# A change to a kernel

A Trainium2 kernel in Tile. Each change is traced through the code before it is run; then its result is given, and at the end why.

## The inputs

From the reference program:

~~~python
kernel_name = 'mk_gnn_resnorm_d2_gnn_r8_4ca959'
~~~

The reference program's inputs, by name, type and shape:

~~~text
x: float32 [1250, 512]
src: int32 [40000]
dst: int32 [40000]
edge_attr_64: float32 [40000, 64]
L0_gnn_ln1_g: float32 [512]
L0_gnn_ln1_b: float32 [512]
L0_gnn_Wl: float32 [512, 512]
L0_gnn_Wr: float32 [512, 512]
L0_gnn_att: float32 [8, 64]
L0_gnn_gat_bias: float32 [512]
L0_gnn_ln2_g: float32 [512]
L0_gnn_ln2_b: float32 [512]
L0_gnn_W1: float32 [512, 2048]
L0_gnn_b1: float32 [2048]
L0_gnn_W2: float32 [2048, 512]
L0_gnn_b2: float32 [512]
L1_gnn_W_e: float32 [64, 512]
L1_gnn_b_e: float32 [512]
L1_gnn_W1: float32 [512, 1024]
L1_gnn_b1: float32 [1024]
L1_gnn_g1: float32 [1024]
L1_gnn_beta1: float32 [1024]
L1_gnn_W2: float32 [1024, 512]
L1_gnn_b2: float32 [512]
L1_gnn_g2: float32 [512]
L1_gnn_beta2: float32 [512]
L1_gnn_eps: float32 []
~~~

## The kernel

This version passes the check below. Parts that the changes do not touch are left out, as marked.

~~~python
from contextlib import ExitStack
import concourse.bass as bass
import concourse.tile as tile
from concourse import mybir
from concourse._compat import with_exitstack
F32 = mybir.dt.float32
BF16 = mybir.dt.bfloat16
I32 = mybir.dt.int32
AF = mybir.ActivationFunctionType
OP = mybir.AluOpType
AX = mybir.AxisListType
PSUM = bass.MemoryType.PSUM
DRAM = bass.MemoryType.DRAM
P = 128
N = 1250
D = 512
HEADS = 8
CH = D // HEADS
E = 40000
ED = 64
FF = 4 * D
KD = D // P
NB = 10
PN = [128] * 9 + [98]
# ... lines 25 to 32 left out
BIG = 1e30
# ... lines 34 to 36 left out
def general_path(ctx, tc, x, src, dst, edge_attr, ln1_g, ln1_b, Wl, Wr, att, gat_bias,
# ... lines 38 to 41 left out
    def after(ins, others, why):
        for o in others:
            tc.add_manual_dep(ins.ins, o.ins.name, sync_dep, reason=why)
    def scatter(table, idx, rows, bound, group, fill):
        s = nc.gpsimd.indirect_dma_start(
            out=table, out_offset=bass.IndirectOffsetOnAxis(ap=idx, axis=0),
            in_=rows, in_offset=None, bounds_check=bound, oob_is_err=False)
        tc.declare_no_dep(s.ins, group=group, reason="rows are unique")
        tc.add_to_no_dep_group(group, s.ins)
        after(s, [fill], "the table is filled first")
        return s
    def gather(rows, table, idx):
        return nc.gpsimd.indirect_dma_start(
            out=rows, out_offset=None, in_=table,
            in_offset=bass.IndirectOffsetOnAxis(ap=idx, axis=0))
    dram = ctx.enter_context(tc.tile_pool(name="dram", bufs=1, space=DRAM))
    xl_t = dram.tile([N, D], F32, name="xl_t")
# ... lines 59 to 62 left out
    xb_t = dram.tile([N, D], F32, name="xb_t")
    agg_t = dram.tile([N, D], F32, name="agg_t")
    aggc_t = dram.tile([NT, D], F32, name="aggc_t")
    const = ctx.enter_context(tc.tile_pool(name="const", bufs=1))
    x_sb = const.tile([P, NB, D], F32, name="x_sb")
    nc.sync.dma_start(x_sb[:, 0:9, :], x[0:1152, :].rearrange("(b p) d -> p b d", p=P))
    nc.sync.dma_start(x_sb[:PN[9], 9, :], x[1152:N, :])
    def row(ap, n, name, pool=const):
        t = pool.tile([P, n], F32, name=name)
        nc.sync.dma_start(t, bass.AP(tensor=ap.tensor, offset=ap.offset, ap=[[0, P], [1, n]]))
        return t
    jp = const.tile([P, P], I32, name="jp")
    nc.gpsimd.iota(jp, pattern=[[1, P]], base=0, channel_multiplier=-1)
    ident = const.tile([P, P], F32, name="ident")
    nc.vector.tensor_scalar(ident, jp, 0.0, None, op0=OP.is_equal)
# ... lines 78 to 87 left out
    ln_eps = const.tile([P, 1], F32, name="ln_eps")
    nc.vector.memset(ln_eps, LN_EPS)
    src_i = const.tile([P, NT], I32, name="src_i")
# ... lines 91 to 93 left out
    first = const.tile([P, 3], F32, name="first")
    att_b = row(att, D, "att_b")
    gatb_b = row(gat_bias, D, "gatb_b")
    ln2g_b = row(ln2_g, D, "ln2g_b")
    ln2b_b = row(ln2_b, D, "ln2b_b")
    b2_b = row(b2, D, "b2_b")
    be_b = row(b_e, D, "be_b")
    eps1 = row(eps, 1, "eps1")
    nc.vector.tensor_scalar(eps1, eps1, 1.0, None, op0=OP.add)
    cols = const.tile([P, 52], F32, name="cols")
    with tc.tile_pool(name="colsp", bufs=1) as cp, tc.tile_pool(name="colsq", bufs=1, space=PSUM) as cq:
        rows = cp.tile([52, P], F32, name="rows")
        at = 0
# ... lines 107 to 109 left out
        pt = cq.tile([P, 52], F32, name="pt")
# ... lines 111 to 114 left out
    def row_stats(pool, mv, b, t):
        st = pool.tile([P, 6], F32, name="st", bufs=3)
        nc.vector.bn_stats(st[:PN[b]], t)
        nc.vector.bn_aggr(mv[:PN[b], b, :], st[:PN[b]])
    def inverse_std(rs, var):
        nc.scalar.activation(rs, var, AF.Sqrt, bias=ln_eps)
        nc.vector.reciprocal(rs, rs)
    with tc.tile_pool(name="fillp", bufs=1) as fp:
# ... lines 123 to 138 left out
        wl = wp.tile([P, KD, D], F32, name="wl")
        nc.sync.dma_start(wl, Wl.rearrange("(k p) d -> p k d", p=P))
        wr = wp.tile([P, KD, D], F32, name="wr")
# ... lines 142 to 144 left out
        sp = s1.enter_context(tc.tile_pool(name="sp", bufs=1))
# ... lines 146 to 195 left out
                    same = sw.tile([EP, EP], BF16, name="same")
# ... lines 197 to 216 left out
        mv = np_.tile([P, NB, 2], F32, name="mv", bufs=1)
# ... lines 218 to 220 left out
        rs = np_.tile([P, NB], F32, name="rs", bufs=1)
# ... lines 222 to 229 left out
            pt = nq.tile([P, KD, P], F32, name="pt1")
            for k in range(KD):
                nc.tensor.transpose(pt[:, k, :pn], h[:pn, k * P:(k + 1) * P], ident[:pn, :pn])
            hT = np_.tile([P, KD, P], F32, name="hT")
            nc.scalar.copy(hT[:, :, :pn], pt[:, :, :pn])
            for w, table in ((wl, xl_t), (wr, xr_t)):
                pm = nq.tile([P, D], F32, name="pm")
                for k in range(KD):
                    nc.tensor.matmul(pm[:pn], hT[:, k, :pn], w[:, k, :], start=(k == 0), stop=(k == KD - 1))
                o = np_.tile([P, D], F32, name="xo", bufs=3)
# ... lines 240 to 244 left out
    w1 = ffw.tile([P, KD, FF], F32, name="w1")
    nc.sync.dma_start(w1, W1.rearrange("(k p) f -> p k f", p=P))
    G = 8
# ... lines 248 to 251 left out
        ep = s2.enter_context(tc.tile_pool(name="ep", bufs=2))
# ... lines 253 to 279 left out
            S = pool.tile([P, 4, P], F32, name="S")
# ... lines 281 to 290 left out
                xr = ep.tile([P, 4, D], F32, name="xr", bufs=3)
# ... lines 292 to 354 left out
    ffx = s23.enter_context(tc.tile_pool(name="ffx", bufs=1))
    w2 = ffx.tile([P, FF // P, D], F32, name="w2")
    nc.sync.dma_start(w2, W2.rearrange("(k p) d -> p k d", p=P))
    x1 = ffx.tile([P, NB, D], F32, name="x1")
    mv = ffx.tile([P, NB, 2], F32, name="mv3")
    nc.vector.memset(mv, 0.0)
    with ExitStack() as s3:
        mp = s3.enter_context(tc.tile_pool(name="mp", bufs=1))
        mw = s3.enter_context(tc.tile_pool(name="mw", bufs=3))
# ... lines 364 to 427 left out
            none = mw.tile([P, 1], F32, name="none")
# ... lines 429 to 437 left out
            den = mw.tile([P, 2, HEADS], F32, name="den")
            nc.vector.tensor_mul(den[:pn, 0, :], w[:pn, 0, :], tb[:pn, D:D + HEADS])
            nc.vector.tensor_mul(den[:pn, 1, :], w[:pn, 1, :], sm[:pn, 0:HEADS])
            rd = mw.tile([P, HEADS], F32, name="rd")
# ... lines 442 to 455 left out
    with ExitStack() as s3:
        mp = s3.enter_context(tc.tile_pool(name="mp2", bufs=1))
        mw = s3.enter_context(tc.tile_pool(name="mw2", bufs=3))
        hp = s3.enter_context(tc.tile_pool(name="hp", bufs=2))
        hq = s3.enter_context(tc.tile_pool(name="hq", bufs=2, space=PSUM))
        rs = mp.tile([P, NB], F32, name="rs3")
        inverse_std(rs, mv[:, :, 1])
        mv2 = mp.tile([P, NB, 2], F32, name="mv4")
        nc.vector.memset(mv2, 0.0)
        for n0, nn in NCH:
# ... lines 466 to 478 left out
            uT = hp.tile([P, FF // P, 512], F32, name="uT", bufs=1)
            for f in range(FF // P):
                pu = hq.tile([P, 512], F32, name="pu", bufs=3)
# ... lines 482 to 488 left out
                py = hq.tile([P, D], F32, name="py")
# ... lines 490 to 499 left out
        for b in range(NB):
# ... lines 501 to 503 left out
            xb = mw.tile([P, D], F32, name="xb")
# ... lines 505 to 507 left out
    vp = ctx.enter_context(tc.tile_pool(name="vp", bufs=1))
# ... lines 509 to 513 left out
    with ExitStack() as s4:
        fp = s4.enter_context(tc.tile_pool(name="fp", bufs=3))
        fq = s4.enter_context(tc.tile_pool(name="fq", bufs=2, space=PSUM))
# ... lines 517 to 519 left out
        for t0 in range(0, NT, 4):
# ... lines 521 to 533 left out
            S = same_dst(fp, fq, t0, n)
            for j in range(n):
                k0 = (j % 2) * ED
# ... lines 537 to 541 left out
            for j in range(n):
                ps = fq.tile([P, D], F32, name="ps5")
# ... lines 544 to 552 left out
    with ExitStack() as s5:
        lp = s5.enter_context(tc.tile_pool(name="lp", bufs=1))
        lw = s5.enter_context(tc.tile_pool(name="lw", bufs=3))
        lq = s5.enter_context(tc.tile_pool(name="lq", bufs=2, space=PSUM))
# ... lines 557 to 560 left out
        hT = lp.tile([P, KD, N], F32, name="hT5")
        agg_read = None
        for b in range(NB):
            pn = PN[b]
            ns = slice(b * P, b * P + pn)
            h = lw.tile([P, D], F32, name="h5")
# ... lines 567 to 578 left out
        def layer(src_t, nk, w, nf, bias, gain, beta, name):
            z = lp.tile([P, nf, N], F32, name=name)
            mv = lp.tile([P, nf, 2], F32, name=name + "mv")
            for f in range(nf):
                st = lw.tile([P, 3, 6], F32, name="st5")
# ... lines 584 to 602 left out
        mv = lp.tile([P, NB, 2], F32, name="mv6")
        nc.vector.memset(mv, 0.0)
        for b in range(NB):
            pn = PN[b]
            pt = lq.tile([P, D], F32, name="pt7", tag="pt6")
            for k in range(KD):
                nc.tensor.transpose(pt[:pn, k * P:(k + 1) * P], z2[:, k, b * P:b * P + pn], ident)
            xv = x_sb[:pn, b, :]
            nc.vector.tensor_add(xv, xv, pt[:pn])
            row_stats(lw, mv, b, xv)
        rs = lp.tile([P, NB], F32, name="rs6")
        inverse_std(rs, mv[:, :, 1])
        for b in range(NB):
            pn = PN[b]
            o = lw.tile([P, D], F32, name="o6")
            nc.vector.tensor_scalar(o[:pn], x_sb[:pn, b, :], mv[:pn, b, 0:1], rs[:pn, b:b + 1],
                                    op0=OP.subtract, op1=OP.mult)
            nc.sync.dma_start(out[b * P:b * P + pn, :], o[:pn])
KB = [56, 40, 37, 35, 33, 32, 31, 29, 27, 25]
# ... lines 622 to 629 stand in the diff
    cut = [k * i // n for i in range(n + 1)]
    return [(a, b - a) for a, b in zip(cut, cut[1:])]
@with_exitstack
def gnn_kernel(ctx, tc, x, src, dst, edge_attr, ln1_g, ln1_b, Wl, Wr, att, gat_bias,
               ln2_g, ln2_b, W1, b1, W2, b2, W_e, b_e, V1, c1, g1, beta1, V2, c2, g2, beta2,
# ... lines 635 to 640 stand in the diff
    def scatter(table, idx, rows, bound, group):
        s = nc.gpsimd.indirect_dma_start(
            out=table, out_offset=bass.IndirectOffsetOnAxis(ap=idx, axis=0),
            in_=rows, in_offset=None, bounds_check=bound, oob_is_err=False)
        tc.declare_no_dep(s.ins, group=group, reason="rows are unique")
        tc.add_to_no_dep_group(group, s.ins)
        return s
    def gather(rows, table, idx):
        return nc.gpsimd.indirect_dma_start(
            out=rows, out_offset=None, in_=table,
            in_offset=bass.IndirectOffsetOnAxis(ap=idx, axis=0))
# ... lines 652 to 657 stand in the diff
        t = pool.tile([P, n], F32, name=name)
        nc.sync.dma_start(t, bass.AP(tensor=ap.tensor, offset=ap.offset, ap=[[0, P], [1, n]]))
        return t
    jp = const.tile([P, P], I32, name="jp")
    nc.gpsimd.iota(jp, pattern=[[1, P]], base=0, channel_multiplier=-1)
    ident = const.tile([P, P], F32, name="ident")
    nc.vector.tensor_scalar(ident, jp, 0.0, None, op0=OP.is_equal)
    ones = const.tile([P, P], F32, name="ones")
    nc.vector.memset(ones, 1.0)
    ln_eps = const.tile([P, 1], F32, name="ln_eps")
    nc.vector.memset(ln_eps, LN_EPS)
    def inverse_std(rs, var):
        nc.scalar.activation(rs, var, AF.Sqrt, bias=ln_eps[:rs.shape[0]])
        nc.vector.reciprocal(rs, rs)
    def row_stats(pool, mv, t):
        st = pool.tile([P, 6], F32, name="st", bufs=3)
        n = t.shape[0]
        nc.vector.bn_stats(st[:n], t)
        nc.vector.bn_aggr(mv, st[:n])
    v_i = const.tile([P, NB], I32, name="v_i")
    v_c = const.tile([P, NB], I32, name="v_c")
    w_i = const.tile([P, NB], I32, name="w_i")
# ... lines 680 to 685 stand in the diff
        d_i = kp.tile([EP, ET], I32, name="d_i")
        nc.sync.dma_start(d_i, dst.rearrange("(p t) -> p t", p=EP))
        d2_i = kp.tile([EP, ET], I32, name="d2_i")
        nc.vector.memset(d2_i, float(1 << 20))
        nc.sync.dma_start(d2_i[0:EP - 1, :], dst[1:1 + (EP - 1) * ET].rearrange("(p t) -> p t", t=ET))
        nc.sync.dma_start(d2_i[EP - 1:EP, 0:ET - 1], dst[None, 1 + (EP - 1) * ET:E])
# ... lines 692 to 706 stand in the diff
            hi_i = hp.tile([EP, ET], I32, name="hi_i")
            nc.vector.tensor_scalar(hi_i, d_i, LOB, None, op0=OP.arith_shift_right)
# ... lines 709 to 719 left out
            pc = kq.tile([HI, LO], F32, name="pc", tag="s")
            for t in range(ET):
                nc.tensor.matmul(pc, oh_hi[:, :, t], oh_lo[:, :, t], start=(t == 0), stop=(t == ET - 1))
# ... lines 723 to 728 stand in the diff
            nc.vector.tensor_copy(cv[:, 1, :], pc)
            base = kp.tile([HI, LO], F32, name="base")
            nc.vector.tensor_tensor_scan(base, cv[:, 1, :], cv[:, 1, :], 0.0, op0=OP.add, op1=OP.max)
            po = kq.tile([HI, 1], F32, name="po", tag="s")
            nc.tensor.matmul(po, upper[:HI, :HI], base[:, LO - 1:LO], start=True, stop=True)
            off = kp.tile([HI, 1], F32, name="off")
            nc.vector.tensor_copy(off, po)
            nc.vector.scalar_tensor_tensor(cv[:, 0, :], base, off, cv[:, 1, :], op0=OP.add, op1=OP.subtract)
# ... lines 737 to 743 stand in the diff
        nc.vector.memset(mv, 0.0)
        for b in range(NB):
# ... lines 746 to 785 stand in the diff
            for j in range(2):
                nc.tensor.matmul(pl[32 * q:32 * q + 32, j, :], cv[:, j, :], hsel[:, q, :], start=True, stop=True)
        rec = kp.tile([P, NB, 4], F32, name="rec")
        nc.vector.memset(rec, 0.0)
        nc.vector.tensor_copy(rec[:, :, 0:2], pl.rearrange("p j b -> p b j"))
        nid = kp.tile([P, NB], F32, name="nid")
# ... lines 792 to 794 left out
        key = kp.tile([P, NB], F32, name="key")
        nc.vector.tensor_scalar(key, rec[:, :, 1], 127.0, 2048.0, op0=OP.min, op1=OP.mult)
        nc.vector.tensor_sub(key, key, nid)
        kd = kp.tile([P, NB, P], F32, name="kd")
        nc.vector.tensor_mul(kd, ident[:, None, :].to_broadcast([P, NB, P]),
                             key[:, :, None].to_broadcast([P, NB, P]))
        pk = kq.tile([P, NB, P], F32, name="pk")
        for b0 in range(0, NB, 4):
            b1_ = min(b0 + 4, NB)
            nc.tensor.matmul(pk[:, b0:b1_, :], ones, kd[:, b0:b1_, :], start=True, stop=True)
        rank = kp.tile([P, NB], F32, name="rank")
        junk = kp.tile([P, NB * P], F32, name="junk")
        for b in range(NB):
            nc.vector.tensor_scalar(junk, pk.rearrange("p b n -> p (b n)"), key[:, b:b + 1], None,
                                    op0=OP.is_gt, op1=OP.add, accum_out=rank[:, b:b + 1])
# ... lines 810 to 815 stand in the diff
        kb = kp.tile([P, NB], F32, name="kb")
        for b in range(NB):
            nc.vector.memset(kb[:, b:b + 1], float(KB[b]))
        first = kp.tile([P, NB], F32, name="first")
        nc.vector.tensor_scalar(first, kb, -1.0, float(E), op0=OP.mult, op1=OP.add)
        nc.vector.tensor_tensor(first, first, so[:, :, 0], op=OP.min)
        nc.vector.tensor_copy(w_i, first)
        nc.vector.tensor_copy(v_i, so[:, :, 2])
        nc.vector.tensor_scalar(v_c, so[:, :, 2], float(N - 1), None, op0=OP.min)
        skip = kp.tile([P, NB], F32, name="skip")
        nc.vector.tensor_sub(skip, so[:, :, 0], first)
        s_n = kp.tile([P, KS], I32, name="s_n")
        src_v = src.rearrange("(e o) -> e o", o=1)
        for b in range(NB):
            gather(s_n[:, KO[b]:KO[b] + KB[b]], src_v, w_i[:, b:b + 1])
# ... lines 831 to 843 left out
        nc.vector.tensor_scalar(src_i, s_f, float(N), None, op0=OP.add)
# ... lines 845 to 854 left out
        nc.vector.tensor_reduce(bad1, pb, axis=AX.X, op=OP.max)
        nc.vector.tensor_scalar(flag, bad1, 1.0, None, op0=OP.min)
        project()
    def short_path():
        with ExitStack() as sa:
            fast = sa.enter_context(tc.tile_pool(name="fast", bufs=1))
            fdram = sa.enter_context(tc.tile_pool(name="fdram", bufs=1, space=DRAM))
            xb_t = fdram.tile([N + 1, D], F32, name="xb_t")
            x_out = fast.tile([P, NB, D], F32, name="x_out")
            be_b = row(b_e, D, "be_b", fast)
            eps1 = row(eps, 1, "eps1", fast)
            nc.vector.tensor_scalar(eps1, eps1, 1.0, None, op0=OP.add)
            with ExitStack() as s1:
                attention(s1, xb_t, x_out, be_b)
            with ExitStack() as s2:
                second(s2, xb_t, x_out, eps1)
# ... lines 871 to 1058 stand in the diff
        nc.sync.dma_start(v1, V1.rearrange("(k p) f -> p k f", p=P))
        v2 = vp.tile([P, 2 * KD, D], F32, name="v2")
        nc.sync.dma_start(v2, V2.rearrange("(k p) d -> p k d", p=P))
# ... lines 1062 to 1065 left out
        hT = vp.tile([P, KD, N], F32, name="hT5")
        z1 = vp.tile([P, 2 * KD, N], F32, name="z1")
        st1 = vp.tile([P, 2 * KD, 3, 6], F32, name="st1")
        lw = s2.enter_context(tc.tile_pool(name="lw2", bufs=2))
        lq = s2.enter_context(tc.tile_pool(name="lq2", bufs=1, space=PSUM))
        def dense(pz, src_t, nk, w, f, i):
            n0, nn = NCH[i]
# ... lines 1073 to 1075 left out
        def first_dense(i):
            n0, nn = NCH[i]
# ... lines 1078 to 1083 left out
        with ExitStack() as s3:
            xp_ = s3.enter_context(tc.tile_pool(name="xsp", bufs=5))
            ep = s3.enter_context(tc.tile_pool(name="ep", bufs=2))
            eq = s3.enter_context(tc.tile_pool(name="eq", bufs=2, space=PSUM))
            hq = s3.enter_context(tc.tile_pool(name="hq", bufs=1, space=PSUM))
# ... lines 1089 to 1110 left out
            def edges(b, at0, cn, eaT, pd):
                for d0 in range(0, cn, 4):
                    dn = min(4, cn - d0)
                    xs = xp_.tile([P, 4, D], F32, name="xs")
                    for j in range(dn):
                        at = at0 + d0 + j
                        gather(xs[:, j, :], xb_t, src_i[:, at:at + 1])
                    for j in range(0, dn, 2):
# ... lines 1119 to 1124 left out
                        xv = xs[:, j:j + m, :]
                        nc.vector.tensor_add(xv, xv, pe[:, :m, :])
# ... lines 1127 to 1133 stand in the diff
                pt = hq.tile([P, KD, P], F32, name="pt6", tag="pt5")
                for k in range(KD):
                    nc.tensor.transpose(pt[:, k, :], h[:, k * P:(k + 1) * P], ident)
                nc.scalar.copy(hT[:, :, b * P:b * P + pn], pt[:, :, :pn])
            units = [(b, e0, en, c0, min(8, en - c0)) for b in range(NB) for e0, en in parts(KB[b], 28)
                     for c0 in range(0, en, 8)]
            work, at = None, 0
            eaT = turn(*units[0])
            for n, (b, e0, en, c0, cn) in enumerate(units):
                if e0 == 0 and c0 == 0:
                    pd = hq.tile([P, 2, D], F32, name="pd")
                    nc.vector.memset(pd, 0.0)
                ahead = turn(*units[n + 1]) if n + 1 < len(units) else None
                for _ in edges(b, KO[b] + e0 + c0, cn, eaT, pd):
                    if work is not None and next(work, 0) == 0:
                        work = None
                eaT = ahead
                if e0 + c0 + cn == KB[b]:
                    finish(b, pd)
                    if b in (3, 7, 9):
                        for _ in work or ():
                            pass
                        work = first_dense(at)
# ... lines 1157 to 1159 left out
        lp = s2.enter_context(tc.tile_pool(name="lp", bufs=1))
# ... lines 1161 to 1177 left out
        st2 = lp.tile([P, KD, 3, 6], F32, name="st2")
# ... lines 1179 to 1190 left out
        def add_back(f):
            for n0, nn in NCH:
                pt = tq.tile([P, 4, P], F32, name="pt7", tag="pz2")
                blocks = range(n0 // P, (n0 + nn + P - 1) // P)
# ... lines 1195 to 1198 left out
                xv = x_out[:, full[0]:full[0] + nb, f * P:(f + 1) * P]
                nc.vector.tensor_add(xv, xv, pt[:, :nb, :])
                for b in blocks:
                    pn = PN[b]
                    if pn < P:
                        xv = x_out[:pn, b, f * P:(f + 1) * P]
# ... lines 1205 to 1211 left out
        mv = lp.tile([P, NB, 2], F32, name="mv6")
# ... lines 1213 to 1215 left out
        rs = lp.tile([P, NB], F32, name="rs6")
# ... lines 1217 to 1226 left out
    args = (x, src, dst, edge_attr, ln1_g, ln1_b, Wl, Wr, att, gat_bias, ln2_g, ln2_b, W1, b1, W2, b2,
# ... lines 1228 to 1237 left out
def kernel(**inputs):
# ... lines 1239 to 1244 left out
    arrays, args = {}, []
    for name in _INS:
# ... lines 1247 to 1250 left out
        args.append(nc.dram_tensor(f"in_{name}_dram", a.shape, _mybir.dt.from_np(a.dtype), kind="ExternalInput").ap())
# ... lines 1252 to 1256 left out
~~~

## The check

Each version is built for the chip and then run in the instruction-level simulator with its race detector on. The run must end, and the outputs must be finite and agree with the reference within bounds. A version can fail by a data race, a semaphore race, a deadlock, NaN or inf, wrong values, a read of memory that it has not written, or a refusal by the build. The simulator fills memory that was never written with NaN and refuses most reads of bytes that still belong to an earlier tile. Tile gives a tile its slot at its first write; tiles of one tag take their slots in the order in which the code first writes them, while other ready work may be reordered; a deadlock over slots is found when the kernel is built.

## Change 1, to the kernel above

~~~diff
--- before.py
+++ after.py
@@ -622,8 +622,11 @@
 KO = [sum(KB[:b]) for b in range(NB)]
 KS = sum(KB)
 NP = NB * P
-XW = D + HEADS
-CN, GB = 4, 7
+CX = CH + 1
+XW = HEADS * CX
+CN, GB = 5, 6
+GN = 20
+ORDER = range(NB - 1, -1, -1)
 NEG = 1e38
 def parts(k, most):
     n = -(-k // most)
@@ -635,6 +638,7 @@
                eps, out):
     nc = tc.nc
     sync_dep = mybir.DependencyInfo(mybir.DependencyClass.Sync, mybir.DependencyReason.DATA)
+    no_sync = mybir.DependencyInfo(mybir.DependencyClass.NoSync, mybir.DependencyReason.DATA)
     def after(ins, others, why):
         for o in others:
             tc.add_manual_dep(ins.ins, o.ins.name, sync_dep, reason=why)
@@ -652,6 +656,7 @@
     dram = ctx.enter_context(tc.tile_pool(name="dram", bufs=1, space=DRAM))
     xl_t = dram.tile([N + 1, XW], F32, name="xl_t")
     hn_t = dram.tile([N, D], F32, name="hn_t")
+    xx_t = dram.tile([N, 2 * D], F32, name="xx_t")
     tab_t = dram.tile([NP, 4], F32, name="tab_t")
     const = ctx.enter_context(tc.tile_pool(name="const", bufs=1))
     def row(ap, n, name, pool=const):
@@ -680,6 +685,7 @@
     src_i = const.tile([P, KS], I32, name="src_i")
     flag = const.tile([1, 1], I32, name="flag")
     cols = const.tile([P, 68], F32, name="cols")
+    ncols = const.tile([P, 2 * KD], F32, name="ncols")
     with ExitStack() as s0:
         kp = s0.enter_context(tc.tile_pool(name="kp", bufs=1))
         kq = s0.enter_context(tc.tile_pool(name="kq", bufs=1, space=PSUM))
@@ -692,15 +698,17 @@
         x_sb = kp.tile([P, NB, D], F32, name="x_sb")
         nc.sync.dma_start(x_sb[:, 0:9, :], x[0:1152, :].rearrange("(b p) d -> p b d", p=P))
         nc.sync.dma_start(x_sb[:PN[9], 9, :], x[1152:N, :])
-        wl = kp.tile([P, KD, XW], F32, name="wl")
+        wl = kp.tile([P, KD, D + HEADS], F32, name="wl")
         nc.sync.dma_start(wl[:, :, 0:D], Wl.rearrange("(k p) d -> p k d", p=P))
-        att_k = row(att, D, "att_k", kp)
+        att_b = row(att, D, "att_b", kp)
         rows = kp.tile([68, P], F32, name="rows")
         at = 0
         for v, n in ((b1, 16), (c1, 8), (g1, 8), (beta1, 8), (c2, 4), (g2, 4), (beta2, 4),
                      (ln1_g, 4), (ln1_b, 4), (ln2_g, 4), (ln2_b, 4)):
             nc.sync.dma_start(rows[at:at + n, :], v.rearrange("(k p) -> k p", p=P))
             at += n
+        gatb_b = row(gat_bias, D, "gatb_b", kp)
+        b2_b = row(b2, D, "b2_b", kp)
         with ExitStack() as s1:
             hp = s1.enter_context(tc.tile_pool(name="hp", bufs=1))
             lo_i = hp.tile([EP, ET], I32, name="lo_i")
@@ -723,6 +731,7 @@
             pt = kq.tile([P, 68], F32, name="pt", tag="s")
             nc.tensor.transpose(pt, rows, ident[:68, :68])
             nc.scalar.copy(cols, pt)
+            nc.scalar.mul(ncols, cols[:, 52:60], -1.0)
             upper = kp.tile([P, P], F32, name="upper")
             nc.vector.tensor_scalar(upper, jp, 0.0, None, op0=OP.is_gt)
             cv = kp.tile([HI, 2, LO], F32, name="cv")
@@ -737,7 +746,7 @@
         lw = s0.enter_context(tc.tile_pool(name="lw", bufs=2))
         lq = s0.enter_context(tc.tile_pool(name="lq", bufs=2, space=PSUM))
         prod = kp.tile([P, KD, D], F32, name="prod")
-        nc.gpsimd.tensor_mul(prod, wl[:, :, 0:D], att_k[:, None, :].to_broadcast([P, KD, D]))
+        nc.gpsimd.tensor_mul(prod, wl[:, :, 0:D], att_b[:, None, :].to_broadcast([P, KD, D]))
         nc.vector.tensor_reduce(wl[:, :, D:], prod.rearrange("p k (h c) -> p k h c", c=CH), axis=AX.X, op=OP.add)
         nc.vector.tensor_scalar(wl[:, :, D:], wl[:, :, D:], 0.2, None, op0=OP.mult)
         mv = lw.tile([P, NB, 2], F32, name="mv", bufs=1)
@@ -746,40 +755,41 @@
             row_stats(lw, mv[:PN[b], b, :], x_sb[:PN[b], b, :])
         rs = lw.tile([P, NB], F32, name="rs", bufs=1)
         inverse_std(rs, mv[:, :, 1])
+        hn = kp.tile([P, NB, D], F32, name="hn")
         for b in range(NB):
             pn = PN[b]
-            nc.vector.tensor_scalar(x_sb[:pn, b, :], x_sb[:pn, b, :], mv[:pn, b, 0:1], rs[:pn, b:b + 1],
+            nc.vector.tensor_scalar(hn[:pn, b, :], x_sb[:pn, b, :], mv[:pn, b, 0:1], rs[:pn, b:b + 1],
                                     op0=OP.subtract, op1=OP.mult)
-            nc.sync.dma_start(hn_t[b * P:b * P + pn, :], x_sb[:pn, b, :])
+            nc.sync.dma_start(hn_t[b * P:b * P + pn, :], hn[:pn, b, :])
         def project():
             hT = kp.tile([P, KD, N], F32, name="hT")
-            zero = kp.tile([1, XW], F32, name="zero")
-            nc.vector.memset(zero[:, 0:D], 0.0)
-            nc.vector.memset(zero[:, D:], -BIG)
-            nc.sync.dma_start(xl_t[N:N + 1, :], zero)
+            zero = kp.tile([1, HEADS, CX], F32, name="zero")
+            nc.vector.memset(zero, 0.0)
+            nc.vector.memset(zero[:, :, CH:], -BIG)
+            nc.sync.dma_start(xl_t[N:N + 1, :], zero.rearrange("p h c -> p (h c)"))
             for n0, nn in NCH:
                 blocks = range(n0 // P, (n0 + nn + P - 1) // P)
                 for k in range(KD):
                     pt = lq.tile([P, 512], F32, name="pt1")
                     for b in blocks:
                         pn = PN[b]
-                        nc.tensor.transpose(pt[:, b * P - n0:b * P - n0 + pn], x_sb[:pn, b, k * P:(k + 1) * P],
+                        nc.tensor.transpose(pt[:, b * P - n0:b * P - n0 + pn], hn[:pn, b, k * P:(k + 1) * P],
                                             ident[:pn, :pn])
                     nc.scalar.activation(hT[:, k, n0:n0 + nn], pt[:, :nn], AF.Identity,
                                          scale=cols[:, 52 + k:53 + k], bias=cols[:, 56 + k:57 + k])
                 for b in blocks:
                     pn = PN[b]
                     ns = slice(b * P, b * P + pn)
-                    o = lw.tile([P, XW], F32, name="xo", bufs=3)
+                    o = lw.tile([P, HEADS, CX], F32, name="xo", bufs=3)
                     pm = lq.tile([P, D], F32, name="pm", bufs=1)
-                    ps = kq.tile([P, HEADS], F32, name="ps", tag="s")
+                    ps = lq.tile([P, HEADS], F32, name="ps", bufs=1)
                     for k in range(KD):
                         nc.tensor.matmul(pm[:pn], hT[:, k, ns], wl[:, k, 0:D], start=(k == 0), stop=(k == KD - 1))
                     for k in range(KD):
                         nc.tensor.matmul(ps[:pn], hT[:, k, ns], wl[:, k, D:], start=(k == 0), stop=(k == KD - 1))
-                    nc.scalar.copy(o[:pn, 0:D], pm[:pn])
-                    nc.scalar.copy(o[:pn, D:], ps[:pn])
-                    nc.sync.dma_start(xl_t[ns, :], o[:pn])
+                    nc.scalar.copy(o[:pn, :, 0:CH], pm[:pn].rearrange("p (h c) -> p h c", c=CH))
+                    nc.scalar.copy(o[:pn, :, CH], ps[:pn])
+                    nc.sync.dma_start(xl_t[ns, :], o[:pn].rearrange("p h c -> p (h c)"))
         pl = kq.tile([P, 2, NB], F32, name="pl", tag="s")
         hsel = ident[0:HI, 0:HI].rearrange("p (b q) -> p q b", q=4)
         for q in range(4):
@@ -810,6 +820,15 @@
         rank_i = kp.tile([P, NB], I32, name="rank_i")
         nc.vector.tensor_copy(rank_i, rank)
         puts = [scatter(tab_t, rank_i[:, b:b + 1], rec[:, b, :], NP - 1, "tab") for b in range(NB)]
+        xx = kp.tile([P, NB, D], F32, name="xx")
+        for j, (o, vec) in enumerate(((xx, gatb_b), (x_sb, b2_b))):
+            for b0, b1_ in ((0, 3), (3, 6), (6, 9), (9, 10)):
+                pn = PN[b0]
+                nc.vector.tensor_tensor(o[:pn, b0:b1_, :], x_sb[:pn, b0:b1_, :],
+                                        vec[:pn, None, :].to_broadcast([pn, b1_ - b0, D]), op=OP.add)
+            cs = slice(j * D, j * D + D)
+            nc.sync.dma_start(xx_t[0:1152, cs].rearrange("(b p) d -> p b d", p=P), o[:, 0:9, :])
+            nc.sync.dma_start(xx_t[1152:N, cs], o[:PN[9], 9, :])
         so = kp.tile([P, NB, 4], F32, name="so")
         ld = nc.sync.dma_start(so, tab_t.rearrange("(b p) w -> p b w", p=P))
         after(ld, puts, "all nodes are placed")
@@ -871,188 +890,261 @@
     def attention(s1, xb_t, x_out, be_b):
         ap = s1.enter_context(tc.tile_pool(name="ap", bufs=1))
         gp = s1.enter_context(tc.tile_pool(name="gp", bufs=GB))
-        zp = s1.enter_context(tc.tile_pool(name="zp", bufs=1))
         sp = s1.enter_context(tc.tile_pool(name="sp", bufs=3))
-        bp = s1.enter_context(tc.tile_pool(name="bp", bufs=2))
-        aq = s1.enter_context(tc.tile_pool(name="aq", bufs=2, space=PSUM))
-        att_b = row(att, D, "att_b", ap)
-        gatb_b = row(gat_bias, D, "gatb_b", ap)
-        b2_b = row(b2, D, "b2_b", ap)
+        bp = s1.enter_context(tc.tile_pool(name="bp", bufs=1))
+        aq = s1.enter_context(tc.tile_pool(name="aq", bufs=1, space=PSUM))
+        last = {}
+        def inorder(engine):
+            class Kept:
+                def __getattr__(self, name):
+                    def call(*args, **kw):
+                        ins = getattr(engine, name)(*args, **kw)
+                        if engine in last:
+                            tc.add_manual_dep(ins.ins, last[engine].ins.name, no_sync, reason="order of the program")
+                        last[engine] = ins
+                        return ins
+                    return call
+            return Kept()
+        V, A, T, G = (inorder(e) for e in (nc.vector, nc.scalar, nc.tensor, nc.gpsimd))
+        def get(rows, table, idx):
+            return G.indirect_dma_start(out=rows, out_offset=None, in_=table,
+                                        in_offset=bass.IndirectOffsetOnAxis(ap=idx, axis=0))
+        def heads(t):
+            return t.rearrange("p (h c) -> p h c", c=CH)
+        wr = ap.tile([P, KD, D], F32, name="wr")
+        nc.sync.dma_start(wr, Wr.rearrange("(k p) d -> p k d", p=P))
+        att_b = bp.tile([P, D], F32, name="att_b", tag="t")
+        nc.sync.dma_start(att_b, bass.AP(tensor=att.tensor, offset=att.offset, ap=[[0, P], [1, D]]))
         none = ap.tile([1, D], F32, name="none")
-        nc.vector.memset(none, -NEG)
+        V.memset(none, -NEG)
         nc.sync.dma_start(xb_t[N:N + 1, :], none)
         low = ap.tile([P, HEADS], F32, name="low")
-        nc.vector.memset(low, -0.1 * BIG)
-        wr = ap.tile([P, KD, D], F32, name="wr")
-        nc.sync.dma_start(wr, Wr.rearrange("(k p) d -> p k d", p=P))
+        V.memset(low, -0.1 * BIG)
         w1 = ap.tile([P, KD, FF], F32, name="w1")
         w2 = ap.tile([P, FF // P, D], F32, name="w2")
+        nxr = aq.tile([P, 2, 512], F32, name="nxr").rearrange("p a b -> p (a b)")[:, 0:XW]
+        patt = aq.tile([P, 2, 512], F32, name="patt").rearrange("p a b -> p (a b)")[:, 0:XW]
+        nxr3 = nxr.rearrange("p (h c) -> p h c", c=CX)
+        V.memset(nxr3[:, :, CH:], -NEG)
+        patt3 = patt.rearrange("p (h c) -> p h c", c=CX)
+        V.memset(patt3[:, :, CH:], 1.0)
+        A.mul(patt3[:, :, 0:CH], heads(att_b), 0.8)
         def load_ffn(ins):
             for k in range(KD):
                 after(nc.sync.dma_start(w1[:, k, :], W1[k * P:(k + 1) * P, :]), [ins], "behind the first gathers")
             for f in range(0, FF // P, 4):
                 after(nc.sync.dma_start(w2[:, f:f + 4, :], W2[f * P:(f + 4) * P, :].rearrange("(f p) d -> p f d", p=P)),
                       [ins], "behind the first gathers")
-        def heads(t):
-            return t.rearrange("p (h c) -> p h c", c=CH)
-        def prepare(b):
-            xp = bp.tile([P, D], F32, name="xp")
-            gather(xp, x, v_c[:, b:b + 1])
-            nc.gpsimd.tensor_add(xp, xp, gatb_b)
+        def rows_of(b):
             xn = bp.tile([P, D], F32, name="xn")
-            gather(xn, hn_t, v_c[:, b:b + 1])
-            pt = aq.tile([P, KD, P], F32, name="pt1", tag="pu")
+            get(xn, hn_t, v_c[:, b:b + 1])
+            xx = bp.tile([P, 2 * D], F32, name="xx", bufs=3)
+            get(xx, xx_t, v_c[:, b:b + 1])
+            return dict(b=b, xn=xn, xx=xx)
+        def xr_of(blk):
+            pt = aq.tile([P, KD, P], F32, name="pt1", tag="pu", bufs=2)
             for k in range(KD):
-                nc.tensor.transpose(pt[:, k, :], xn[:, k * P:(k + 1) * P], ident)
-            xT = bp.tile([P, KD, P], F32, name="xT", bufs=1)
+                T.transpose(pt[:, k, :], blk["xn"][:, k * P:(k + 1) * P], ident)
+            xT = bp.tile([P, KD, P], F32, name="xT")
             for k in range(KD):
-                nc.scalar.activation(xT[:, k, :], pt[:, k, :], AF.Identity,
-                                     scale=cols[:, 52 + k:53 + k], bias=cols[:, 56 + k:57 + k])
-            pxr = aq.tile([P, D], F32, name="pxr")
+                A.activation(xT[:, k, :], pt[:, k, :], AF.Identity,
+                             scale=ncols[:, k:k + 1], bias=ncols[:, KD + k:KD + k + 1])
+            pm = aq.tile([P, D], F32, name="pm", tag="pu", bufs=2)
             for k in range(KD):
-                nc.tensor.matmul(pxr, xT[:, k, :], wr[:, k, :], start=(k == 0), stop=(k == KD - 1))
-            return xp, pxr
-        def gat():
-            ready = prepare(0)
-            merge = None
-            for b in range(NB):
-                xp, pxr = ready
-                acc = bp.tile([P, D], F32, name="acc", bufs=3)
-                cuts = parts(KB[b], 16)
-                state = dict(m=low, den=None)
-                for k0, n in cuts:
-                    S = sp.tile([P, 17, HEADS], F32, name="S")
-                    lin = sp.tile([P, 16, HEADS], F32, name="lin")
-                    chunks = []
-                    for c0, cn in parts(n, CN):
-                        xg = gp.tile([P, CN, XW], F32, name="xg")
-                        for j in range(cn):
-                            at = KO[b] + k0 + c0 + j
-                            gather(xg[:, j, :], xl_t, src_i[:, at:at + 1])
-                        z = zp.tile([P, CN, D], F32, name="z")
-                        zn = z[:, :cn, :]
-                        nc.vector.tensor_tensor(zn, xg[:, :cn, 0:D], pxr[:, None, :].to_broadcast([P, cn, D]),
-                                                op=OP.add)
-                        nc.vector.scalar_tensor_tensor(zn, zn, 0.0, att_b[:, None, :].to_broadcast([P, cn, D]),
-                                                       op0=OP.max, op1=OP.mult)
-                        nc.vector.tensor_reduce(S[:, c0:c0 + cn, :].rearrange("p n h -> p (n h)"),
-                                                zn.rearrange("p n (h c) -> p (n h) c", c=CH), axis=AX.X, op=OP.add)
-                        nc.scalar.copy(lin[:, c0:c0 + cn, :], xg[:, :cn, D:])
-                        chunks.append((c0, cn, xg))
-                        yield
-                    if k0 + n == KB[b] and b + 1 < NB:
-                        ready = prepare(b + 1)
-                    m_old = state["m"]
-                    m = sp.tile([P, HEADS], F32, name="m")
-                    nc.vector.scalar_tensor_tensor(S[:, :n, :], S[:, :n, :], 0.8, lin[:, :n, :],
-                                                   op0=OP.mult, op1=OP.add)
-                    nc.vector.tensor_reduce(m, S[:, :n, :].rearrange("p n h -> p h n"), axis=AX.X, op=OP.max)
-                    nc.vector.tensor_tensor(m, m, m_old, op=OP.max)
-                    nc.vector.tensor_copy(S[:, n, :], m_old)
-                    state["m"] = m
-                    w = sp.tile([P, 17, HEADS], F32, name="w")
-                    nc.vector.tensor_tensor(S[:, :n + 1, :], S[:, :n + 1, :],
-                                            m[:, None, :].to_broadcast([P, n + 1, HEADS]), op=OP.subtract)
-                    nc.scalar.activation(w[:, :n + 1, :], S[:, :n + 1, :], AF.Exp)
-                    if merge:
-                        merge()
-                    gd = sp.tile([P, HEADS], F32, name="gd")
-                    nc.vector.tensor_reduce(gd, w[:, :n, :].rearrange("p n h -> p h n"), axis=AX.X, op=OP.add)
-                    pacc = aq.tile([P, D], F32, name="pacc")
-                    for c0, cn, xg in chunks:
-                        xv = xg[:, :cn, 0:D].rearrange("p n (h c) -> p n h c", c=CH)
-                        nc.vector.tensor_mul(xv, xv, w[:, c0:c0 + cn, :, None].to_broadcast([P, cn, HEADS, CH]))
-                        for j in range(cn):
-                            nc.tensor.matmul(pacc, ident, xg[:, j, 0:D], start=(c0 + j == 0), stop=(c0 + j == n - 1))
-                    def merge(b=b, acc=acc, pacc=pacc, gd=gd, r=w[:, n, :], state=state, first=(k0 == 0),
-                              last=(k0 + n == KB[b]), xp=xp):
-                        if first:
-                            state["den"] = gd
-                            ins = nc.scalar.copy(acc, pacc)
-                            if b == 0:
-                                load_ffn(ins)
-                        else:
-                            nc.vector.tensor_mul(heads(acc), heads(acc), r[:, :, None].to_broadcast([P, HEADS, CH]))
-                            nc.vector.tensor_add(acc, acc, pacc)
-                            den = sp.tile([P, HEADS], F32, name="den")
-                            nc.vector.tensor_mul(den, state["den"], r)
-                            nc.vector.tensor_add(den, den, gd)
-                            state["den"] = den
-                        if last:
-                            rd = sp.tile([P, HEADS], F32, name="rd")
-                            nc.vector.tensor_scalar(rd, state["den"], 1e-16, None, op0=OP.add)
-                            nc.vector.reciprocal(rd, rd)
-                            nc.vector.tensor_mul(heads(acc), heads(acc), rd[:, :, None].to_broadcast([P, HEADS, CH]))
-                            nc.vector.tensor_add(acc, acc, xp)
-                            done.append((b, acc))
-                    yield
-            merge()
-        def norm(mv, t, o):
-            row_stats(sp, mv, t)
-            rs = sp.tile([P, 1], F32, name="rs")
-            inverse_std(rs, mv[:, 1:2])
-            nc.vector.tensor_scalar(o, t, mv[:, 0:1], rs, op0=OP.subtract, op1=OP.mult)
-        def ffn(blocks):
-            nn = len(blocks) * P
-            hT = bp.tile([P, KD, 2 * P], F32, name="hT", bufs=1)
-            ys = []
-            for i, (b, x1) in enumerate(blocks):
-                yb = bp.tile([P, D], F32, name="yb")
-                gather(yb, x, v_c[:, b:b + 1])
-                nc.gpsimd.tensor_add(yb, yb, b2_b)
-                ys.append(yb)
-                h = bp.tile([P, D], F32, name="h")
-                norm(sp.tile([P, 2], F32, name="mv2"), x1, h)
-                pt = aq.tile([P, KD, P], F32, name="pt2", tag="pu")
-                for k in range(KD):
-                    nc.tensor.transpose(pt[:, k, :], h[:, k * P:(k + 1) * P], ident)
-                for k in range(KD):
-                    nc.scalar.activation(hT[:, k, i * P:(i + 1) * P], pt[:, k, :], AF.Identity,
-                                         scale=cols[:, 60 + k:61 + k], bias=cols[:, 64 + k:65 + k])
-            yield
-            py = [aq.tile([P, D], F32, name="py") for _ in blocks]
-            last = None
-            for f in range(FF // P + 1):
-                if f < FF // P:
-                    pu = aq.tile([P, 2 * P], F32, name="pu", tag="pu")
+                T.matmul(pm, xT[:, k, :], wr[:, k, :], start=(k == 0), stop=(k == KD - 1))
+            blk["xr"] = bp.tile([P, D], F32, name="xr")
+            A.copy(blk["xr"], pm)
+        def ffn(blk):
+            b, x1 = blk["b"], blk["acc"]
+            def norm(t, o):
+                mv = sp.tile([P, 2], F32, name="mv2")
+                st = sp.tile([P, 6], F32, name="st2")
+                V.bn_stats(st, t)
+                V.bn_aggr(mv, st)
+                rs = sp.tile([P, 1], F32, name="rs")
+                A.activation(rs, mv[:, 1:2], AF.Sqrt, bias=ln_eps)
+                yield True
+                V.reciprocal(rs, rs)
+                V.tensor_scalar(o, t, mv[:, 0:1], rs, op0=OP.subtract, op1=OP.mult)
+            h = bp.tile([P, D], F32, name="h", bufs=2)
+            yield from norm(x1, h)
+            pt = aq.tile([P, KD, P], F32, name="pt2", tag="pu", bufs=2)
+            for k in range(KD):
+                T.transpose(pt[:, k, :], h[:, k * P:(k + 1) * P], ident)
+            hT = bp.tile([P, KD, P], F32, name="hT")
+            for k in range(KD):
+                A.activation(hT[:, k, :], pt[:, k, :], AF.Identity,
+                             scale=cols[:, 60 + k:61 + k], bias=cols[:, 64 + k:65 + k])
+            py = aq.tile([P, D], F32, name="py")
+            nf = FF // P
+            uTs = []
+            for f in range(nf + 2):
+                if f < nf:
+                    pu = aq.tile([P, P], F32, name="pu", tag="pu", bufs=2)
                     for k in range(KD):
-                        nc.tensor.matmul(pu[:, :nn], w1[:, k, f * P:(f + 1) * P], hT[:, k, :nn],
-                                         start=(k == 0), stop=(k == KD - 1))
-                    uT = bp.tile([P, 2 * P], F32, name="uT", bufs=3)
-                    nc.scalar.activation(uT[:, :nn], pu[:, :nn], AF.Gelu, bias=cols[:, f:f + 1])
-                if last is not None:
-                    for i in range(len(blocks)):
-                        nc.tensor.matmul(py[i], last[:, i * P:(i + 1) * P], w2[:, f - 1, :],
-                                         start=(f == 1), stop=(f == FF // P))
-                last = uT
-                yield
-            for i, (b, x1) in enumerate(blocks):
-                yb = ys[i]
-                nc.vector.tensor_add(yb, yb, x1)
-                nc.vector.tensor_add(yb, yb, py[i])
-                norm(sp.tile([P, 2], F32, name="mv3"), yb, x_out[:, b, :])
-                xb = bp.tile([P, D], F32, name="xb", tag="h")
-                nc.vector.tensor_add(xb, x_out[:, b, :], be_b)
-                scatter(xb_t, v_i[:, b:b + 1], xb, N - 1, "xb")
-            yield
-        done, at, work = [], 0, None
-        groups = [2, 2, 2, 2, 1, 1]
-        for _ in gat():
-            for _ in range(2 if len(done) >= 8 else 1):
-                if work is not None and next(work, 0) == 0:
-                    work = None
-                if work is None and groups and len(done) >= at + groups[0]:
-                    n = groups.pop(0)
-                    work = ffn(done[at:at + n])
-                    at += n
-        while work is not None or groups:
-            if work is None:
-                n = groups.pop(0)
-                work = ffn(done[at:at + n])
-                at += n
-            for _ in work:
-                pass
-            work = None
+                        T.matmul(pu, w1[:, k, f * P:(f + 1) * P], hT[:, k, :], start=(k == 0), stop=(k == KD - 1))
+                    uT = bp.tile([P, P], F32, name="uT", bufs=4)
+                    A.activation(uT, pu, AF.Gelu, bias=cols[:, f:f + 1])
+                    uTs.append(uT)
+                if f >= 2:
+                    T.matmul(py, uTs[f - 2], w2[:, f - 2, :], start=(f == 2), stop=(f == nf + 1))
+                yield False
+            y = blk["xx"][:, D:]
+            V.tensor_add(y, y, x1)
+            held.pop(0)
+            yield True
+            V.tensor_add(y, y, py)
+            yield from norm(y, x_out[:, b, :])
+            xb = bp.tile([P, D], F32, name="xb", tag="h", bufs=2)
+            V.tensor_add(xb, x_out[:, b, :], be_b)
+            late.append((b, xb))
+        def flush():
+            while late:
+                b, xb = late.pop(0)
+                s = G.indirect_dma_start(
+                    out=xb_t, out_offset=bass.IndirectOffsetOnAxis(ap=v_i[:, b:b + 1], axis=0),
+                    in_=xb, in_offset=None, bounds_check=N - 1, oob_is_err=False)
+                tc.declare_no_dep(s.ins, group="xb", reason="rows are unique")
+                tc.add_to_no_dep_group("xb", s.ins)
+        late, done, going, held = [], [], [], []
+        def advance(parts_):
+            for _ in range(parts_):
+                if not going and done:
+                    going.append(ffn(done.pop(0)))
+                if not going:
+                    return
+                try:
+                    if next(going[0]):
+                        return
+                except StopIteration:
+                    going.pop()
+        def scores(g, c):
+            c0, cn = g["cuts"][c]
+            xg = gp.tile([P, CN, XW], F32, name="xg")
+            for j in range(cn):
+                at = KO[g["b"]] + g["k0"] + c0 + j
+                get(xg[:, j, :], xl_t, src_i[:, at:at + 1])
+            z = ap.tile([P, CN, XW], F32, name="z")
+            zn = z[:, :cn, :]
+            V.tensor_tensor(zn, xg[:, :cn, :], nxr[:, None, :].to_broadcast([P, cn, XW]), op=OP.max)
+            V.tensor_tensor(zn, zn, patt[:, None, :].to_broadcast([P, cn, XW]), op=OP.mult)
+            V.tensor_reduce(g["S"][:, c0:c0 + cn, :].rearrange("p n h -> p (n h)"),
+                            zn.rearrange("p n (h c) -> p (n h) c", c=CX), axis=AX.X, op=OP.add)
+            g["xg"].append(xg)
+        def softmax(g):
+            n, S, blk = g["n"], g["S"], g["blk"]
+            m_old = blk["m"]
+            m = sp.tile([P, HEADS], F32, name="m")
+            V.tensor_reduce(m, S[:, :n, :].rearrange("p n h -> p h n"), axis=AX.X, op=OP.max)
+            V.tensor_tensor(m, m, m_old, op=OP.max)
+            V.tensor_copy(S[:, n, :], m_old)
+            blk["m"] = m
+            g["w"] = w = sp.tile([P, GN + 1, HEADS], F32, name="w")
+            V.tensor_tensor(S[:, :n + 1, :], S[:, :n + 1, :], m[:, None, :].to_broadcast([P, n + 1, HEADS]),
+                            op=OP.subtract)
+            A.activation(w[:, :n + 1, :], S[:, :n + 1, :], AF.Exp)
+        def by_act(g, j):
+            c = [i for i, (c0, cn) in enumerate(g["cuts"]) if c0 <= j < c0 + cn][0]
+            xg = g["xg"][c]
+            for h in range(HEADS):
+                xv = xg[:, j - g["cuts"][c][0], h * CX:h * CX + CH]
+                A.activation(xv, xv, AF.Copy, scale=g["w"][:, j, h:h + 1])
+        def add_up(g, j, c):
+            xv = g["xg"][c][:, j - g["cuts"][c][0], :].rearrange("p (h c) -> p h c", c=CX)[:, :, 0:CH]
+            T.matmul(g["pacc"].rearrange("p (h c) -> p h c", c=CH), ident, xv, start=(j == 0), stop=(j == g["n"] - 1))
+        def weigh(g):
+            w, n = g["w"], g["n"]
+            g["gd"] = gd = sp.tile([P, HEADS], F32, name="gd")
+            V.tensor_reduce(gd, w[:, :n, :].rearrange("p n h -> p h n"), axis=AX.X, op=OP.add)
+            g["pacc"] = aq.tile([P, D], F32, name="pacc")
+            mine = n - g["act"]
+            for c, (c0, cn) in enumerate(g["cuts"]):
+                k = min(cn, mine - c0)
+                if k > 0:
+                    xv = g["xg"][c][:, :k, :].rearrange("p n (h c) -> p n h c", c=CX)[:, :, :, 0:CH]
+                    V.tensor_mul(xv, xv, w[:, c0:c0 + k, :, None].to_broadcast([P, k, HEADS, CH]))
+                for j in range(c0, c0 + cn):
+                    if j >= mine:
+                        if j >= mine + 2:
+                            by_act(g, j)
+                        if (j - mine) % 2:
+                            advance(1)
+                    add_up(g, j, c)
+        def merge(g):
+            blk, r, gd, pacc = g["blk"], g["w"][:, g["n"], :], g["gd"], g["pacc"]
+            if g["first"]:
+                while len(held) > 1:
+                    advance(1)
+                held.append(blk)
+                blk["den"] = gd
+                blk["acc"] = bp.tile([P, D], F32, name="acc", bufs=2)
+                ins = A.copy(blk["acc"], pacc)
+                if g["b"] == ORDER[0]:
+                    load_ffn(ins)
+                return
+            acc = blk["acc"]
+            den = sp.tile([P, HEADS], F32, name="den")
+            V.tensor_mul(den, blk["den"], r)
+            V.tensor_add(den, den, gd)
+            blk["den"] = den
+            if not g["last"]:
+                V.tensor_mul(heads(acc), heads(acc), r[:, :, None].to_broadcast([P, HEADS, CH]))
+                V.tensor_add(acc, acc, pacc)
+                return
+            rd = sp.tile([P, 2, HEADS], F32, name="rd")
+            V.tensor_scalar(rd[:, 0, :], den, 1e-16, None, op0=OP.add)
+            V.reciprocal(rd[:, 0, :], rd[:, 0, :])
+            V.tensor_mul(rd[:, 1, :], rd[:, 0, :], r)
+            t = bp.tile([P, D], F32, name="t")
+            V.tensor_mul(heads(acc), heads(acc), rd[:, 1, :, None].to_broadcast([P, HEADS, CH]))
+            V.tensor_mul(heads(t), heads(pacc), rd[:, 0, :, None].to_broadcast([P, HEADS, CH]))
+            V.tensor_add(acc, acc, blk["xx"][:, 0:D])
+            V.tensor_add(acc, acc, t)
+            done.append(blk)
+        groups = []
+        for b in ORDER:
+            cuts = parts(KB[b], GN)
+            for k0, n in cuts:
+                groups.append(dict(b=b, k0=k0, n=n, first=(k0 == 0), last=(k0 + n == KB[b]), cuts=parts(n, CN),
+                                   act=n * 3 // 10, xg=[]))
+        blk = rows_of(ORDER[0])
+        xr_of(blk)
+        A.copy(nxr3[:, :, 0:CH], heads(blk["xr"]))
+        weighing = merging = ahead = None
+        for i, g in enumerate(groups):
+            if g["first"]:
+                if i:
+                    blk = ahead
+                blk["m"] = low
+            g["blk"] = blk
+            g["S"] = sp.tile([P, GN + 1, HEADS], F32, name="S")
+            for c in range(len(g["cuts"])):
+                scores(g, c)
+                if c == 0:
+                    if g["last"] and i + 1 < len(groups):
+                        ahead = rows_of(groups[i + 1]["b"])
+                    advance(3)
+                    if merging:
+                        merge(merging)
+                    if weighing:
+                        weigh(weighing)
+                    merging = weighing
+                    flush()
+                if c == 1 and ahead and g["last"]:
+                    xr_of(ahead)
+                advance(3)
+            if g["last"] and ahead:
+                A.copy(nxr3[:, :, 0:CH], heads(ahead["xr"]))
+            softmax(g)
+            for j in range(g["n"] - g["act"], g["n"])[:2]:
+                by_act(g, j)
+            weighing = g
+        merge(merging)
+        weigh(weighing)
+        merge(weighing)
+        while going or done:
+            advance(1)
+        flush()
     def second(s2, xb_t, x_out, eps1):
         vp = s2.enter_context(tc.tile_pool(name="vp", bufs=1))
         v1 = vp.tile([P, KD, 2 * D], F32, name="v1")
@@ -1127,7 +1219,7 @@
                         nc.vector.scalar_tensor_tensor(pd[:, :m, :], xv, 0.0, pd[:, :m, :], op0=OP.max, op1=OP.add)
                     yield
             def finish(b, pd):
-                h = ep.tile([P, D], F32, name="h5")
+                h = ep.tile([P, D], F32, name="h5", bufs=1)
                 nc.vector.scalar_tensor_tensor(h, x_out[:, b, :], eps1, pd[:, 0, :], op0=OP.mult, op1=OP.add)
                 nc.vector.tensor_add(h, h, pd[:, 1, :])
                 pn = PN[b]
~~~

### Trace

1. The hunks, in order.
- Constants: `CX` 65, `XW` 520 (unchanged size, interleaved per head), `CN` 5, `GB` 6, `GN` 20, reversed `ORDER`; `no_sync`.
- New DRAM `xx_t`, new `ncols` from `cols[:, 52:60]`.
- `wl` keeps 520 columns; `att_b`, `gatb_b`, `b2_b` in `kp`.
- Normalised rows go to new `hn`; `xl_t` rows interleaved; `ps` moves to `lq`, `bufs=1`.
- `xx` and `x_sb` plus biases are stored to `xx_t`.
- `attention` rewritten: `inorder` chains, PSUM `nxr`, `patt`, `pu`, `py`, `pacc`; tags `xg`, `z`, `xn`, `xx`, `acc`, `h`, `t`.
- `h5` gets `bufs=1`.

2. First-phase PSUM. `kq`: tag `s` 1 bank, `pk` 5120 B, 3 banks. `lq`: `pt1` 2, `pm` 1, `ps` 1. Total 8 of the 8 banks; lines 845 to 854, which make `pb`, are left out. First-phase SBUF grows by about 44 KiB (`hn`, `xx`, two rows); left-out tiles prevent a total.

3. `xx_t`. Trip j=0 reads raw `x_sb` into `xx`; j=1 adds `b2_b` in place afterwards. Block 9 uses `pn` 98 in write and store. All 1250 rows are filled, and `v_c` is clamped to N-1.

4. Attention PSUM: `nxr` 2, `patt` 2, `pu` 2, `py` 1, `pacc` 1: 8 banks. All PSUM writes are fp32. `V.tensor_tensor(zn, xg..., nxr...)` and the `patt` product take one PSUM input each, the limit in the Trainium skill, "PSUM — Partial Sum Buffer". Columns 0:520 are covered by `memset` on `CH:` and the copy on `0:CH`.

5. Attention SBUF in bytes per partition.
- `ap`: `wr` 8192, `none` 2048, `low` 32, `w1` 32768, `w2` 32768, `z` 10400: 86208.
- `gp`: 6 × 10400 = 62400.
- `bp`: `t` 2048, `xn` 2048, `xx` 12288, `xT` 2048, `xr` 2048, `h` 4096, `hT` 2048, `uT` 2048, `acc` 4096: 32768.
- `sp`: `S` and `w` 3 × 672 × 2 = 4032, small tags about 800.
- `fast`: 20480 + 2048 + 32 = 22560. `const`: `jp`, `ident`, `ones` 1536, `src_i` 1380, rest about 500.
Sum about 212,200 against about 212,800 usable, about 208 KiB by "SBUF — State Buffer". It fits by some 600 B; padding or unseen tiles could erase that.

6. Arithmetic. `ncols` negates gain and bias, so `nxr` holds -xr. max(xl, -xr) = relu(xl+xr) - xr, and the -xr term is constant per node and head, so it cancels in the softmax. Column 64 gives max(lin, -1e38) × 1 = lin; the pad row gives -1e30, against `low` -1e29, weight 0. In `merge`, `KB` 25 to 56 with `GN` 20 gives 2 or 3 groups, so first and last never coincide. The final scaling acc·r/den + pacc/den + xx is correct.

7. Do six `xg` slots suffice? Groups have n = 12 to 20, so at most 4 chunks (n=40 splits 20, 20). `weigh(weighing)` comes after chunk 0 of the next group: 4 + 1 = 5 live. Chunk 1 takes the sixth; chunk 2 needs a slot freed by `add_up`, already traced. For the `xg` slots GpSimd waits only on earlier program points.

8. `pacc`, one slot. Iteration i runs `merge(g[i-2])`, then `weigh(g[i-1])`, then `merging = weighing`. The readers of `pacc` for g[i-2] precede the new matmuls. i=0: neither. i=1: weigh g0. i=2: merge g0, weigh g1. The tail merges the second last, weighs and merges the last. `S`, `w`: `w` of g[i-2] is read at iteration i chunk 0, before `softmax(g)` writes a third: inside 3. `gd` of a first group is read as `den` one iteration after; at most 2 live. `m`: 2 live.

9. `acc`, two slots. `while len(held) > 1: advance(1)` runs until the older block's `V.tensor_add(y, y, x1)`, the last read of its `acc`, pops `held`. Can the Python loop spin? held[0] is two blocks back, merged last before held[1] was merged first, so it is in `done` or `going`, and it progresses.

10. `xx`, three slots. `rows_of` for block B is called in the last group of B-1 and needs `xx` of B-3, whose last read is `norm(y, ...)` at the end of its `ffn`. `ffn` has 1 + 18 + 1 + 1 yields and an end, about 22 steps. Block 9 (groups 0, 1) is merged at iteration 3; block 6 is fetched in iteration 5, the last group of block 7, chunk 0. n values: 12, 13 | 13, 14 | 14, 15, three chunks each. Iteration 3 after the merge: `weigh(g2)` act 3, j-mine=1 gives 1 step (the True yield); then `advance(3)` × 3 = 9: total 10. Iteration 4: 3, merge g2 (held has one, no loop), weigh g3 act 4 gives 2, then 9: total 24 nominal. True yields cut the calls short: step 15 after `weigh`, 18, then step 19 (False, f=17) and step 20 (True) end the call after chunk 1; after chunk 2, step 21 (True, in `norm`) returns at once. Step 22, `V.tensor_scalar(o, t, ...)` reading `y`, remains untraced at the end of iteration 4.

11. Iteration 5, chunk 0: `scores(g, 0)`, then `rows_of(6)` traces `get(xx, ...)` while `xx` of blocks 9, 8, 7 are all live; the `advance(3)` that finishes block 9 follows. The gather waits for a later VectorE instruction. Is that a cycle? The V chain before step 22 holds only the `scores` ops of chunk 0, whose gathers precede the blocked `get` on G. Step 22 needs `rs` from step 21, already traced. It writes `xb` with tag `h`, two slots: `h` of block 9 was released by its transposes. VectorE thus reaches the read, the slot frees, and the gather goes on. No cycle for this block.

12. The next case: block 8, merged at iteration 5 chunk 0, `xx` needed at iteration 7. Iteration 5: weigh g4 act 4 gives 2 steps, 9 more: 11. Iteration 6 (n=15): 3 gives 14; merge g4 was at iteration 6 with held = [8], no loop; weigh g5 act 4: 16; then 19; then 20 (True); then 21 (True). Again only step 22 is left, and it comes directly after `rows_of`. Block 7: iteration 7 (n=16, four chunks) gives 2 + 12 = 14, so it finishes within iteration 8. Later blocks have as many chunks or more: blocks 4 to 1 have four chunks per group, block 0 three groups.

13. Tag `h` against `flush`. `xb` waits in `late` until the next chunk 0. If step 22 and the next `ffn` start fall in one interval, `xb` and the new `h` take two slots; a third needs 20 further steps, after a `flush`. `xn` and `xr`, one slot each, are read in the iteration that writes them. `att_b` leaves tag `t` after `A.mul` at the start. The `A.copy` into `nxr3` follows the last `scores` of the block, and column 64 stays.

14. `load_ffn` is traced at merge g0, iteration 2, before the first `ffn` at iteration 3. Activation-scale pointers `w[:, j, h:h+1]` are fp32 [P,1]. Matmul output `pacc` viewed [P,8,64] is contiguous, one bank.

15. No certain fault was found. The thinnest margins are SBUF, some 600 B, and PSUM at exactly 8 banks, both pointing to a refusal if exceeded. The riskiest access is `get(xx, xx_t, ...)` for blocks 6 and 5, closed by the `advance(3)` right after `rows_of`. The forecast is a pass.

Verdict before the run: it passes the check (chance of passing: 62 in 100).

### Result

The version passed the check.

## Why change 1 passed

A near version deadlocked:

~~~text
DeadlockException: Deadlock detected!
Tile xx_2271 (needed by I-2274, InstDMACopy from kernel.py::901) is waiting for a slot of tag 'xx' (without tag= or offset=, a tile's tag is its name) of pool 'bp' (bufs=3); all of that tag's slots are held by xx_1187, xx_1432, xx_1846.
If the tiles on a line above must be live at the same time, raise bufs= for their tag or give some of them another tag.
  line 1341, in kernel: with _tile.TileContext(nc) as tc:
~~~

From that version to this one:

~~~diff
--- before.py
+++ after.py
@@ -992,4 +992,5 @@
             y = blk["xx"][:, D:]
             V.tensor_add(y, y, x1)
+            held.pop(0)
             yield True
             V.tensor_add(y, y, py)
@@ -1006,5 +1007,5 @@
                 tc.declare_no_dep(s.ins, group="xb", reason="rows are unique")
                 tc.add_to_no_dep_group("xb", s.ins)
-        late, done, going = [], [], []
+        late, done, going, held = [], [], [], []
         def advance(parts_):
             for _ in range(parts_):
@@ -1073,4 +1074,7 @@
             blk, r, gd, pacc = g["blk"], g["w"][:, g["n"], :], g["gd"], g["pacc"]
             if g["first"]:
+                while len(held) > 1:
+                    advance(1)
+                held.append(blk)
                 blk["den"] = gd
                 blk["acc"] = bp.tile([P, D], F32, name="acc", bufs=2)
@@ -1120,5 +1124,5 @@
                     if g["last"] and i + 1 < len(groups):
                         ahead = rows_of(groups[i + 1]["b"])
-                    advance(2)
+                    advance(3)
                     if merging:
                         merge(merging)
@@ -1129,5 +1133,5 @@
                 if c == 1 and ahead and g["last"]:
                     xr_of(ahead)
-                advance(2)
+                advance(3)
             if g["last"] and ahead:
                 A.copy(nxr3[:, :, 0:CH], heads(ahead["xr"]))
~~~

The tightest place is tag `xx`, `bufs=3`. `rows_of` writes the fourth tile while the block three back may still be inside `ffn`, whose 22nd step, `V.tensor_scalar(o, t, ...)` on `y`, is the last read. The rule comes from the code and the message: a tile waits for a slot of its tag, and `inorder` chains later gathers behind the waiting `get`. The freeing read must therefore be traced before the next `scores`, whose VectorE ops need those gathers.

With `advance(3)` at both places, blocks 9 and 8 stand at step 21 when `rows_of` fetches blocks 6 and 5. The `advance(3)` directly after it traces step 22.

With `advance(2)`, counted by hand, block 9 still finishes before chunk 1. Block 8 is at step 15 when block 5 is fetched: 17 after `advance(2)`, 19 after `weigh`, 20 at `yield True`. Then `scores` for chunk 1 puts VectorE ops ahead of steps 21 and 22, and their gathers sit behind the blocked `get`. This fits the message: `xx_2271` waits on `xx_1187`, `xx_1432` and `xx_1846`, likely block 5 on blocks 8, 7 and 6. That deadlock was found at build and gave no program.

On a chip. No chip run of this version is shown, and a pass in the simulator leaves that open.

The trace in hindsight. Steps 10 to 12 decided it: they counted the `ffn` steps up to each `rows_of` and found only step 22 left for blocks 9 and 8, traced before chunk 1. Step 13 is false at the end of the loop. The `xb` of block 1 is traced in iteration 20 after the last `flush` inside the loop, so `h` and then `xb` of block 0 follow with no `flush` between; two slots still suffice because `h` is freed by its transposes. Step 13 also missed that in the last group `ahead` is still block 0, so `xr_of(ahead)` reads its `xn` again three iterations after the write, which is harmless because no later `xn` is written. The result settles both doubts of step 15: SBUF fit, with about 600 B spare by the count of step 5, and both PSUM sums of 8 banks built. Step 2 rested on left-out lines, for `pb` and for the first-phase SBUF total. Step 5 estimated the small tags and the padding.

To carry over. When a generator is advanced a fixed number of steps between chunks and engine order is chained by manual edges, count its steps, early returns included, up to each new tile of a full tag. The read that frees the slot must be traced before any instruction on its engine that depends on work queued behind the waiting write.
